# A change to a kernel

A Trainium2 kernel in raw Bass. Each change is traced through the code before it is run; then its result is given, and at the end why.

## The inputs

From the reference program:

~~~python
kernel_name = 'mk_xattn_ffn_d4_seqx_r4_22c72f'
~~~

The reference program's inputs, by name, type and shape:

~~~text
x: float32 [8, 256, 256]
ctx_768: float32 [8, 256, 192]
mask_BxS2_bf1: bool [8, 256]
L0_xattn_Wq: float32 [256, 256]
L0_xattn_Wk: float32 [192, 256]
L0_xattn_Wv: float32 [192, 256]
L0_xattn_Wo: float32 [256, 256]
L0_ffn_Wr: float32 [256, 8]
L0_ffn_W1: float32 [8, 256, 1024]
L0_ffn_W2: float32 [8, 1024, 256]
L1_xattn_Wv: float32 [128, 256]
L1_xattn_bv: float32 [128]
L1_xattn_Wt: float32 [128, 192]
L1_xattn_bt: float32 [128]
L1_ffn_wqkv: float32 [2, 256, 1536]
L1_ffn_q_scale: float32 [2, 64]
L1_ffn_k_scale: float32 [2, 64]
L1_ffn_wo: float32 [2, 512, 256]
L1_ffn_ln_g: float32 [2, 256]
L1_ffn_ln_b: float32 [2, 256]
L1_ffn_w1: float32 [2, 256, 1364]
L1_ffn_b1: float32 [2, 1364]
L1_ffn_w2: float32 [2, 682, 256]
L1_ffn_b2: float32 [2, 256]
L2_xattn_Wq: float32 [256, 256]
L2_xattn_bq: float32 [256]
L2_xattn_Wk: float32 [192, 256]
L2_xattn_bk: float32 [256]
L2_xattn_Wv: float32 [192, 256]
L2_xattn_bv: float32 [256]
L2_xattn_Wo: float32 [256, 256]
L2_xattn_bo: float32 [256]
L2_xattn_scale: float32 [1]
L2_ffn_Wg: float32 [256, 8]
L2_ffn_W1: float32 [8, 256, 1024]
L2_ffn_b1: float32 [8, 1024]
L2_ffn_W2: float32 [8, 1024, 256]
L2_ffn_b2: float32 [8, 256]
L2_ffn_Ws1: float32 [256, 1024]
L2_ffn_bs1: float32 [1024]
L2_ffn_Ws2: float32 [1024, 256]
L2_ffn_bs2: float32 [256]
L3_xattn_Wq: float32 [256, 256]
L3_xattn_Wk: float32 [192, 256]
L3_xattn_Wv: float32 [192, 256]
L3_xattn_Wo: float32 [256, 256]
L3_xattn_bo: float32 [256]
L3_ffn_router_weight: float32 [16, 256]
L3_ffn_router_bias: float32 [16]
L3_ffn_w_gate: float32 [16, 128, 256]
L3_ffn_w_up: float32 [16, 128, 256]
L3_ffn_w_down: float32 [16, 256, 128]
~~~

## The kernel

This version passes the check below. Parts that the changes do not touch are left out, as marked.

~~~python
from contextlib import ExitStack
import numpy as np
import concourse.bass as bass
from concourse import mybir
F32 = mybir.dt.float32
BF16 = mybir.dt.bfloat16
F32R = mybir.dt.float32r
U8, U32, I32 = mybir.dt.uint8, mybir.dt.uint32, mybir.dt.int32
ALU = mybir.AluOpType
ACT = mybir.ActivationFunctionType
AX_X = mybir.AxisListType.X
ds = bass.ds
P = 128
B, S, D = 8, 256, 256
# ... lines 15 to 24 left out
HEADS, HD, SLOT = 16, 16, 32
# ... lines 26 to 31 left out
DEPTH, LH, LD, WIN = 2, 8, 64, 128
# ... lines 33 to 38 left out
qk_put v_proj v_put scored max_put max_turned q_topped scored_T exped weighed summed o_normed o_turned o_put y_done
# ... lines 40 to 83 left out
        self.ps = ctx.enter_context(nc.psum_tensor("ps", [P, 8, 512], F32))
# ... lines 85 to 135 left out
        diff, scaled, both, square = self.diff[at], self.scaled[at], self.sum[at], self.square[at]
# ... lines 137 to 293 left out
                return nc.scalar.activation(dst, src, ACT.Identity, scale=affine[:, 0, k:k + 1], bias=affine[:, 1, k:k + 1])
            for t in range(NT):
                act.wait_ge(*turned(t + 1))
                put_half(c.xT[:, 0, t * P:(t + 1) * P], c.ps[:, t % RING, 0:P], 0)
                n = P - t % 2
                put_half(c.xT[:, 1, t * P + 1:t * P + 1 + n], c.ps[:, t % RING, P:P + n], 1).then_inc(put.sem, 1)
            act.wait_ge(*first_made(1))
            put_half(c.xT[:, 1].rearrange("p (b s) -> p b s", s=S)[:, :, 0], c.ps[:, F_BANK, 0:B], 1)
    stepped.spent(count[0])
    for sgn, n in ((halves, 1), (shifted, 1), (variance, len(NORM_GROUPS)), (powered, len(NORM_GROUPS)),
                   (raised, len(NORM_GROUPS)), (raised_put, len(NORM_GROUPS)), (normed, NT), (turned, NT), (put, NT),
                   (first_set, 1), (first_made, 1)):
        sgn.spent(n)
def xattn_phase(c, tag, masked=False, scale=0.25, biased=False, scale_in=False):
    nc, ctx, dram = c.nc, ExitStack(), c.dram
    names = ("weights_in", "mask_step", "k_proj", "k_put", "k_rest_put", "q_proj", "q_put", "q_rest_put", "dve_step",
             "variance", "powered", "normed", "turned", "xT_put", "v_proj", "v_put", "scored", "max_put",
             "max_turned", "q_topped", "scored_T", "exped", "weighed", "o_put", "o_turned", "inverted", "o_normed",
             "on_turned", "on_put", "y_done", "y_added", "bias_added")
    (loaded, mstep, k_proj, k_put, k_rest, q_proj, q_put, q_rest, stepped, variance, powered, normed, turned, x_put, v_proj, v_put, scored, max_put, max_turned, topped, scored_T, exped, weighed, o_put, o_turned, inverted, o_normed, on_turned, on_put, y_done, y_added, bias_added) = (
        c.sig(n) for n in names)
    k_sent, q_sent, rows_set = c.sig("keys_sent"), c.sig("queries_sent"), c.sig("rows_set")
    k_in = [c.sig("first_keys_in"), c.sig("second_keys_in"), c.sig("third_keys_in")]
    q_in = [c.sig("even_queries_in"), c.sig("odd_queries_in")]
# ... lines 318 to 324 stand in the diff
    ROWS_M = 3 * HD + masked
    MAX_AT = ROWS_M
    ROWS_S = ROWS_M + 1
    K_LOADS = 6 + 2 * masked
    with ctx:
        def sb(name, shape, dt=F32):
            return c.sb("xa_" + name, shape, dt, ctx)
        wq, wk, wv, wo = (sb(n, [P, KD, D]) for n in ("wq", "wk", "wv", "wo"))
        qcol = sb("qcol", [P, KD]) if scale_in else None
        qscale = sb("qscale", [P, 1]) if scale_in else None
        bo = sb("bo", [P, 1, D]) if biased else None
        khl, qhl = sb("khl", [P, 2, KD, S], F32R), sb("qhl", [P, 2, KD, S], F32R)
        ks, qs = sb("ks", [P, K_BUFS, PAIRS, S], F32R), sb("qs", [P, Q_BUFS, PAIRS, S], F32R)
        xs = sb("row", [P, 4, D])
        rstd, var = sb("rstd", [P, NT]), sb("var", [P, NT])
        moments = Moments(c, sb, [P, NT])
        mean = moments.mean
        consts = sb("consts", [1, 2, S])
        va = sb("v", [P, 2, 2, HEADS, SLOT])
        mx, mxT = sb("mx", [P, 2, 2, P]), sb("mxT", [P, 2, S], F32R)
        ot, on, onT = sb("ot", [P, 2, CH, S]), sb("on", [P, 2, D]), sb("onT", [P, KD, S])
        rec = sb("rec", [P, 2, HEADS])
        pT = c.xn[:].rearrange("p a d -> p (a d)").rearrange("p (h k q) -> p h k q", h=SLOTS, k=2)
        if masked:
# ... lines 349 to 375 left out
        def _(sp):
# ... lines 377 to 393 left out
            def stack_keys(b):
                sp.wait_ge(*k_sent(16 * b + 16))
                if b >= K_BUFS:
                    sp.wait_ge(*scored_T(HEADS * (b - K_BUFS + 1)))
                parts = dram["x_keys"][b].rearrange("(a g j r) t -> a j r g t", a=2, g=PAIRS, j=2)
                for j in range(2):
                    for n, part in enumerate((0, 0, 1)):
                        at = 64 * j + HD * n
                        sp.dma_start(ks[at:at + HD, b % K_BUFS].bitcast(F32), parts[part, j]
                                     ).then_inc(k_in[b % 3].sem, 16)
                    if masked:
                        at = 64 * j + 3 * HD
                        sp.dma_start(ks[at:at + 1, b % K_BUFS].bitcast(F32),
                                     mbias[:, b * S:(b + 1) * S].bitcast(F32).unsqueeze(1).to_broadcast([1, PAIRS, S])
                                     ).then_inc(k_in[b % 3].sem, 16)
            def stack_queries(b):
                sp.wait_ge(*q_sent(16 * b + 16))
                if b >= Q_BUFS:
                    sp.wait_ge(*scored_T(HEADS * (b - Q_BUFS + 1)))
                parts = dram["x_queries"][b].rearrange("(a g j r) t -> a j r g t", a=2, g=PAIRS, j=2)
                for j in range(2):
                    for n, part in enumerate((0, 1, 0)):
                        at = 64 * j + HD * n
                        sp.dma_start(qs[at:at + HD, b % Q_BUFS].bitcast(F32), parts[part, j]
                                     ).then_inc(q_in[b % 2].sem, 16)
            if masked:
                sp.wait_ge(*mstep(MSTEPS))
            send_keys(0)
            stack_keys(0)
            send_queries(0)
            stack_queries(0)
            send_keys(1)
            stack_keys(1)
            send_queries(1)
            stack_queries(1)
            send_keys(2)
            stack_keys(2)
            for b in range(B):
                if b + 2 < B:
                    send_queries(b + 2)
                    stack_queries(b + 2)
                if b + 3 < B:
                    send_keys(b + 3)
                    stack_keys(b + 3)
        @block.tensor
# ... lines 439 to 445 stand in the diff
                for k in range(KD):
                    for t in range(2):
                        ins = nc.tensor.transpose(c.ps[:, W_BANK, k * S + t * P:k * S + (t + 1) * P],
                                                  xs[:, 2 * (b % 2) + t, k * P:(k + 1) * P], c.ident[:])
                ins.then_inc(turned.sem, 1)
            def project_keys(b):
                pe.wait_ge(*q_rest(b))
                if b == 2:
                    pe.wait_ge(*v_put(1))
                for ch in range(KD):
                    for k in range(KD):
                        ins = nc.tensor.matmul(c.ps[:, W_BANK, ch * S:(ch + 1) * S], wk[:, k, ch * P:(ch + 1) * P],
                                               c.ctxT[:, k, b * S:(b + 1) * S], start=(k == 0), stop=(k == KD - 1))
                ins.then_inc(k_proj.sem, 1)
            def project_queries(b):
                pe.wait_ge(*x_put(b + 1))
                for ch in range(KD):
                    for k in range(KD):
                        ins = nc.tensor.matmul(c.ps[:, W_BANK, ch * S:(ch + 1) * S], wq[:, k, ch * P:(ch + 1) * P],
                                               c.xT[:, k, b * S:(b + 1) * S], start=(k == 0), stop=(k == KD - 1))
                ins.then_inc(q_proj.sem, 1)
            def project_values(b):
                if b:
                    pe.wait_ge(*k_rest(min(b + 3, B)))
                pe.wait_ge(*q_rest(min(b + 2, B)))
                pe.wait_ge(*v_put(b))
                for kt in range(2):
                    at = b * S + kt * P
                    for k in range(KD):
                        ins = nc.tensor.matmul(c.ps[:, W_BANK, kt * D:(kt + 1) * D], c.ctxT[:, k, at:at + P],
                                               wv[:, k], start=(k == 0), stop=(k == KD - 1))
                ins.then_inc(v_proj.sem, 1)
            def score(b, h, qt):
                r, n = 64 * (h % 2), h // 2
                ins = nc.tensor.matmul(c.ps[:, M_BANK + h % 2, qt * S:(qt + 1) * S],
                                       qs[r:r + ROWS_M, b % Q_BUFS, n, qt * P:(qt + 1) * P],
                                       ks[r:r + ROWS_M, b % K_BUFS, n], start=True, stop=True)
                if qt:
                    ins.then_inc(scored.sem, 1)
            def score_T(b, n, h, kt):
                r = 64 * (h % 2)
                ins = nc.tensor.matmul(c.ps[:, S_BANK + (HEADS * b + n) % 3, kt * S:(kt + 1) * S],
                                       ks[r:r + ROWS_S, b % K_BUFS, h // 2, kt * P:(kt + 1) * P],
# ... lines 489 to 509 stand in the diff
                    pe.wait_ge(*y_added(b - 1))
                else:
                    pe.wait_ge(*o_normed(2 * b - 2))
                for qt in range(2):
                    ins = nc.tensor.transpose(c.ps[:, Y_BANK, qt * P:(qt + 1) * P], mx[:, half, qt], c.ident[:])
                ins.then_inc(max_turned.sem, 1)
            def weigh(b, ch):
                pe.wait_ge(*exped(HEADS * b + HPCH * (ch + 1)))
                pe.wait_ge(*o_put(CH * b + ch))
                if ch == 0:
                    pe.wait_ge(*v_put(b + 1))
                for kt in range(2):
                    for j in range(HPCH):
                        h = ch * HPCH + j
                        ins = nc.tensor.matmul(c.ps[j * SLOT:(j + 1) * SLOT, O_BANK, 0:S], va[:, b % 2, kt, h],
                                               pT[:, h % SLOTS, kt], start=(kt == 0), stop=(kt == 1),
                                               tile_position=(0, j * SLOT))
                ins.then_inc(weighed.sem, 1)
            def turn_out(b, qt):
                pe.wait_ge(*o_put(CH * b + CH))
                if qt:
                    pe.wait_ge(*o_normed(2 * b + 1))
                else:
                    pe.wait_ge(*(topped(2 * b + 4) if b + 1 < B else y_added(b)))
                for ch in range(CH):
                    ins = nc.tensor.transpose(c.ps[:, Y_BANK, ch * P:(ch + 1) * P],
                                              ot[:, b % 2, ch, qt * P:(qt + 1) * P], c.ident[:])
                ins.then_inc(o_turned.sem, 1)
            def turn_back(b):
                pe.wait_ge(*o_normed(2 * b + 2))
                pe.wait_ge(*topped(min(2 * b + 5, 2 * B)))
                for k in range(KD):
                    for qt in range(2):
                        ins = nc.tensor.transpose(c.ps[:, Y_BANK, k * S + qt * P:k * S + (qt + 1) * P],
                                                  on[:, qt, k * P:(k + 1) * P], c.ident[:])
                ins.then_inc(on_turned.sem, 1)
            def output(b):
                pe.wait_ge(*on_put(b + 1))
                for qt in range(2):
                    for k in range(KD):
                        ins = nc.tensor.matmul(c.ps[:, Y_BANK, qt * D:(qt + 1) * D], onT[:, k, qt * P:(qt + 1) * P],
                                               wo[:, k], start=(k == 0), stop=(k == KD - 1))
                ins.then_inc(y_done.sem, 1)
            pe.wait_ge(*loaded(16 * n_loads))
            pe.wait_ge(*mstep(MSTEPS))
            project_keys(0)
            turn_rows(0)
            project_queries(0)
            project_keys(1)
# ... lines 559 to 604 stand in the diff
            turn_back(B - 1)
            output(B - 1)
        @block.scalar
        def _(act):
            bank = c.ps[:, W_BANK].rearrange("p (c t) -> p c t", c=KD)
            def put_rows(b):
                act.wait_ge(*turned(b + 1))
                nc.scalar.copy(c.xT[:, :, b * S:(b + 1) * S], bank).then_inc(x_put.sem, 1)
            def lead_keys(b):
                act.wait_ge(*k_proj(b + 1))
                act.wait_ge(*k_sent(16 * b))
                if masked:
                    ins = nc.scalar.activation(khl[:, 0], bank, ACT.Identity, scale=anyk[:, b:b + 1])
                else:
                    ins = nc.scalar.copy(khl[:, 0], bank)
                ins.then_inc(k_put.sem, 1)
            def lead_queries(b):
                act.wait_ge(*q_proj(b + 1))
                act.wait_ge(*q_sent(16 * b))
                if scale_in:
                    for ch in range(KD):
                        ins = nc.scalar.activation(qhl[:, 0, ch], bank[:, ch], ACT.Identity, bias=qcol[:, ch:ch + 1])
                else:
                    ins = nc.scalar.copy(qhl[:, 0], bank)
                ins.then_inc(q_put.sem, 1)
            def put_values(b):
                act.wait_ge(*v_proj(b + 1))
                act.wait_ge(*weighed(CH * (b - 1)))
                nc.scalar.copy(va[:, b % 2, :, :, 0:HD],
                               c.ps[:, W_BANK].rearrange("p (k h d) -> p k h d", k=2, h=HEADS)).then_inc(v_put.sem, 1)
            def put_maxima(b, half):
                act.wait_ge(*max_turned(2 * b + half + 1))
                act.wait_ge(*max_in[half](32 * b))
                nc.scalar.copy(mxT[0:HALF, half], c.ps[0:HALF, Y_BANK, 0:S]).then_inc(topped.sem, 1)
            def send_maxima(b, half):
                act.wait_ge(*topped(2 * b + half + 1))
                act.dma_start(dram["x_maxima"][b, half], mxT[0:HALF, half].bitcast(F32)
                              ).then_inc(max_sent[half].sem, 16)
            def top_queries(b, half):
                act.wait_ge(*max_sent[half](16 * b + 16))
                for j in range(2):
                    at = 64 * j + MAX_AT
                    act.dma_start(qs[at:at + 1, b % Q_BUFS, 4 * half:4 * half + 4].bitcast(F32),
                                  dram["x_maxima"][b:b + 1, half, 4 * j:4 * j + 4]).then_inc(max_in[half].sem, 16)
            def weights(b, n):
                h = n ^ 1
                act.wait_ge(*scored_T(HEADS * b + n + 1))
                act.wait_ge(*weighed(CH * b + h // HPCH - 1))
                nc.scalar.activation(pT[:, h % SLOTS].rearrange("p k q -> p (k q)"),
                                     c.ps[:, S_BANK + (HEADS * b + n) % 3], ACT.Exp).then_inc(exped.sem, 1)
            def put_o(b, ch):
                act.wait_ge(*weighed(CH * b + ch + 1))
                if ch == 0:
                    act.wait_ge(*o_turned(2 * b - 2))
                nc.scalar.copy(ot[:, b % 2, ch], c.ps[:, O_BANK, 0:S]).then_inc(o_put.sem, 1)
            def put_back(b):
                act.wait_ge(*on_turned(b + 1))
                act.wait_ge(*y_done(b))
                nc.scalar.copy(onT[:].rearrange("p k q -> p (k q)"), c.ps[:, Y_BANK]).then_inc(on_put.sem, 1)
            act.wait_ge(*consts_set(1))
            for j in range(2):
                at = 64 * j + MAX_AT
                act.dma_start(ks[at:at + 1].bitcast(F32).rearrange("p n g s -> p (n g) s"),
                              consts[:, 0:1].to_broadcast([1, K_BUFS * PAIRS, S])).then_inc(rows_set.sem, 16)
                if masked:
                    act.dma_start(qs[at - 1:at].bitcast(F32).rearrange("p n g s -> p (n g) s"),
                                  consts[:, 1:2].to_broadcast([1, Q_BUFS * PAIRS, S])).then_inc(rows_set.sem, 16)
            act.wait_ge(*mstep(MSTEPS))
            lead_keys(0)
            put_rows(0)
            lead_queries(0)
            lead_keys(1)
            put_rows(1)
            lead_queries(1)
            put_values(0)
            put_maxima(0, 0)
# ... lines 681 to 718 stand in the diff
            for half in range(2):
                act.wait_ge(*max_in[half](32 * B))
        @block.vector
        def _(dve):
            bank = c.ps[:, W_BANK].rearrange("p (c t) -> p c t", c=KD)
            chain = Steps(stepped)
            def find_moments(n):
                lo, hi = GROUPS[n]
                if masked:
                    for t in range(lo, hi):
                        ins = tile_stats(c, t)
                    chain.link(dve, ins)
                st, at = c.stats[:, lo:hi], (slice(None), slice(lo, hi))
                chain.link(dve, moments.join(dve, chain, at, (st[:, :, 0, 1], st[:, :, 1, 1]),
                                             (st[:, :, 0, 2], st[:, :, 1, 2]), D // 4, mean[at], moments.total[at]))
                nc.vector.tensor_scalar(var[at], moments.total[at], 1.0 / D, EPS, ALU.mult, ALU.add
                                        ).then_inc(variance.sem, 1)
                count[0] = chain.n
            def normalise_rows(b):
                dve.wait_ge(*powered(1 if 2 * b < GROUPS[0][1] else 2))
                dve.wait_ge(*turned(b - 1))
                for t in range(2):
                    n = 2 * b + t
                    ins = nc.vector.tensor_scalar(xs[:, 2 * (b % 2) + t], c.x[:, n], mean[:, n:n + 1],
                                                  rstd[:, n:n + 1], ALU.subtract, ALU.mult)
# ... lines 744 to 762 left out
            def rest_keys(b):
                dve.wait_ge(*k_put(b + 1))
                if masked:
                    ins = nc.vector.scalar_tensor_tensor(khl[:, 1], bank, anyk[:, b:b + 1], khl[:, 0].bitcast(F32),
                                                         ALU.mult, ALU.subtract)
                else:
                    ins = nc.vector.tensor_tensor(khl[:, 1], bank, khl[:, 0].bitcast(F32), ALU.subtract)
                ins.then_inc(k_rest.sem, 1)
            def rest_queries(b):
                dve.wait_ge(*q_put(b + 1))
                if scale_in:
                    for ch in range(KD):
                        ins = nc.vector.scalar_tensor_tensor(qhl[:, 1, ch], bank[:, ch], qcol[:, ch:ch + 1],
                                                             qhl[:, 0, ch].bitcast(F32), ALU.add, ALU.subtract)
                else:
                    ins = nc.vector.tensor_tensor(qhl[:, 1], bank, qhl[:, 0].bitcast(F32), ALU.subtract)
                ins.then_inc(q_rest.sem, 1)
            def maximum(b, h):
                half, col = h // HALF, 4 * (h % 2) + h % HALF // 2
                dve.wait_ge(*scored(HEADS * b + h + 1))
                if h % HALF == 0:
                    dve.wait_ge(*max_turned(2 * (b - 1) + half + 1))
                nc.vector.tensor_reduce(mx[:, half, :, col],
                                        c.ps[:, M_BANK + h % 2].rearrange("p (t n) -> p t n", t=2), AX_X, ALU.max
                                        ).then_inc(max_put.sem, 1)
            def normalise_out(b, qt):
                dve.wait_ge(*o_turned(2 * b + qt + 1))
                if qt == 0:
                    dve.wait_ge(*on_turned(b))
                heads = c.ps[:, Y_BANK].rearrange("p (h s) -> p h s", h=HEADS)
                nc.vector.reciprocal(rec[:, qt], heads[:, :, HD]).then_inc(inverted.sem, 1)
                dve.wait_ge(*inverted(2 * b + qt + 1))
                nc.vector.tensor_tensor(on[:, qt].rearrange("p (h d) -> p h d", h=HEADS), heads[:, :, 0:HD],
                                        rec[:, qt].unsqueeze(2).to_broadcast([P, HEADS, HD]), ALU.mult
                                        ).then_inc(o_normed.sem, 1)
            def add(b):
                dve.wait_ge(*y_done(b + 1))
                if biased:
                    dve.wait_ge(*bias_added(b + 1))
                xb = c.x[:, 2 * b:2 * b + 2].rearrange("p t d -> p (t d)")
                nc.vector.tensor_tensor(xb, xb, c.ps[:, Y_BANK], ALU.add).then_inc(y_added.sem, 1)
            def measure(b):
                dve.wait_ge(*y_added(b + 1))
                for t in range(2):
                    tile_stats(c, 2 * b + t)
            normalise_rows(0)
            rest_keys(0)
            normalise_rows(1)
            rest_queries(0)
            rest_keys(1)
            find_moments(1)
            rest_queries(1)
            for h in range(HEADS):
                maximum(0, h)
                if h == 11:
                    normalise_rows(2)
# ... lines 819 to 840 stand in the diff
            add(B - 1)
            measure(B - 1)
    loaded.spent(16 * n_loads)
    rows_set.spent(16 * 2 * (1 + masked))
    consts_set.spent(1)
    stepped.spent(count[0])
    for sgn in (variance, powered):
        sgn.spent(len(GROUPS))
    mstep.spent(MSTEPS)
    if biased:
        bias_added.spent(B)
    for sgn in (k_sent, q_sent):
        sgn.spent(16 * B)
    for n in range(3):
        k_in[n].spent(16 * K_LOADS * len(range(n, B, 3)))
    for par in range(2):
        q_in[par].spent(16 * 6 * (B // 2))
        max_sent[par].spent(16 * B)
        max_in[par].spent(32 * B)
    for sgn, n in ((k_proj, 1), (k_put, 1), (k_rest, 1), (q_proj, 1), (q_put, 1), (q_rest, 1),
                   (normed, 1), (turned, 1), (x_put, 1), (v_proj, 1), (v_put, 1), (scored, HEADS),
                   (max_put, HEADS), (max_turned, 2), (topped, 2), (scored_T, HEADS), (exped, HEADS), (weighed, CH),
                   (o_put, CH), (o_turned, 2), (inverted, 2), (o_normed, 2), (on_turned, 1), (on_put, 1), (y_done, 1),
                   (y_added, 1)):
# ... lines 865 to 887 left out
def softmax_router(c, tag, top, weights, slots, rows_back, firsts, passed=None, shared=None):
    nc, ctx = c.nc, ExitStack()
    loaded, made, copied, step_s = c.sig("weights_in"), c.sig("logits"), c.sig("logitsT_put"), c.sig("dve_step")
    shifted, exped, chosen, counted = c.sig("shifted"), c.sig("exped"), c.sig("chosen"), c.sig("counted")
    with ctx:
# ... lines 893 to 899 left out
        before, run = sb("before", [P, 2, NT, E]), sb("run", [P, NT, E])
# ... lines 901 to 928 left out
        def _(act):
# ... lines 930 to 933 left out
            nc.scalar.activation(pr[:].rearrange("p t e -> p (t e)"), v[:].rearrange("p t e -> p (t e)"),
                                 ACT.Exp).then_inc(exped.sem, 1)
# ... lines 936 to 938 left out
        def _(dve):
# ... lines 940 to 947 left out
            dve.wait_ge(*exped(1))
# ... lines 949 to 991 left out
            for n in range(top):
# ... lines 993 to 995 left out
                step.link(dve, nc.vector.tensor_reduce(weights[:, n], gt[:, :, 1], AX_X, ALU.add))
# ... lines 997 to 1000 left out
            if top == 2:
                step.link(dve, nc.vector.tensor_tensor(s[:], weights[:, 0], weights[:, 1], ALU.add))
                step.link(dve, nc.vector.tensor_scalar(s[:], s[:], 1e-9, None, ALU.add))
                step.link(dve, nc.vector.reciprocal(s[:], s[:]))
                step.link(dve, nc.vector.tensor_tensor(weights[:], weights[:],
# ... lines 1006 to 1013 left out
    for sgn in (shifted, exped, chosen, counted):
# ... lines 1015 to 1145 left out
def expert_phases(c, tag):
# ... lines 1147 to 1154 left out
    with ctx:
        weights = c.sb("weights", [P, top, NT], ctx=ctx)
# ... lines 1157 to 1164 left out
        softmax_router(c, tag, top, weights, slots, rows_back, firsts, passed, shared)
# ... lines 1166 to 1180 left out
        def experts(eng, body, after=None, pairs=(0, E // 2)):
# ... lines 1182 to 1240 left out
        def _(dve):
# ... lines 1242 to 1252 left out
            for t in range(NT):
# ... lines 1254 to 1256 left out
                for n in range(top):
# ... lines 1258 to 1260 left out
                    nc.vector.scalar_tensor_tensor(xt, got, weights[:, n, t:t + 1], xt, ALU.mult, ALU.add
# ... lines 1262 to 1285 left out
def grouped_router(c, cw, x_lead, x_less, first):
    nc, ctx = c.nc, ExitStack()
    loaded, made, copied, step_s = c.sig("weights_in"), c.sig("logits"), c.sig("logitsT_put"), c.sig("dve_step")
    scored, lead_put, rest_put = c.sig("exped"), c.sig("x_lead_put"), c.sig("x_rest_put")
    n, per = E3, E3 // NGRP3
    with ctx:
# ... lines 1292 to 1295 left out
        score, choice, hot = sb("score", [P, NT, n]), sb("choice", [P, NT, n]), sb("hot", [P, NT, n])
# ... lines 1297 to 1314 left out
        def _(act):
# ... lines 1316 to 1319 left out
            nc.scalar.activation(score[:].rearrange("p t e -> p (t e)"), c.ps[:, 2, 0:NT * n], ACT.Sigmoid
# ... lines 1321 to 1335 left out
        def _(dve):
# ... lines 1337 to 1339 left out
            step.link(dve, nc.vector.tensor_tensor(choice[:], score[:], bias[:].to_broadcast([P, NT, n]), ALU.add))
# ... lines 1341 to 1366 left out
            step.link(dve, nc.vector.tensor_tensor(hot[:], hot[:], score[:], ALU.mult))
# ... lines 1368 to 1381 left out
def grouped_experts(c):
# ... lines 1383 to 1389 left out
    with ctx:
# ... lines 1391 to 1432 left out
        def following(step, e, par, g, more):
            if g + 1 < NG:
                step(e, par, g + 1)
            elif more:
# ... lines 1437 to 1597 left out
def local_projections(c, d, z, qT, kT, v, t1, t2, wqkv, w_in, fetch):
# ... lines 1599 to 1604 left out
    HALF = LD // 2
    with ctx:
# ... lines 1607 to 1620 left out
        def rotate(engine, eng, step, tt, side):
            a = t1[:, tt, side].rearrange("p (h d) -> p h d", h=LH)
            b = t2[:, tt, side].rearrange("p (h d) -> p h d", h=LH)
            for lo, hi in ((0, HALF), (HALF, LD)):
                src = a[:, :, HALF - lo:HALF - lo + HALF]
                step.mark(engine.tensor_tensor(
                    b[:, :, lo:hi], src, tab[:, side, 1, tt, lo:hi].unsqueeze(1).to_broadcast([P, LH, HALF]), ALU.mult))
# ... lines 1628 to 1651 left out
        def _(pe):
            def turn_rows(i, bank_read):
                pe.wait_ge(*z_staged(i + 1))
                pe.wait_ge(*bank_read)
                for k in range(KD):
                    for tt in range(2):
                        ins = nc.tensor.transpose(c.ps[:, 6, k * S + tt * P:k * S + (tt + 1) * P],
                                                  zst[:, tt, k * P:(k + 1) * P], c.ident[:])
                ins.then_inc(h_turned.sem, 1)
# ... lines 1661 to 1682 left out
            turn_rows(0, h_put(0))
# ... lines 1684 to 1686 left out
            turn_rows(1, h_put(1))
            with pe.Fori(1, B - 1) as i:
# ... lines 1689 to 1691 left out
                turn_rows(i + 1, qk_put(4 * i - 2))
# ... lines 1693 to 1700 left out
        def _(act):
            def put_rows(i):
                act.wait_ge(*h_turned(i + 1))
                act.wait_ge(*qkv_done(2 * i))
                nc.scalar.copy(hs[:, 0, :], c.ps[:, 6, 0:S])
                nc.scalar.copy(hs[:, 1, 1:S], c.ps[:, 6, S:2 * S - 1]).then_inc(h_put.sem, 1)
            def take(i, tt, between=None):
# ... lines 1708 to 1711 left out
                if between is not None:
                    put_rows(between)
# ... lines 1714 to 1721 left out
            put_rows(0)
# ... lines 1723 to 1736 left out
        def _(dve):
            dve.wait_ge(*loaded(32))
            step = Steps(pair_s)
            for side in range(2):
# ... lines 1741 to 1743 left out
                for lo, hi in ((0, HALF), (HALF, LD)):
                    step.mark(nc.vector.tensor_tensor(
                        tab[:, side, 1, :, lo:hi], rope[:, side, 1, :, lo:hi],
                        g[:, HALF - lo:HALF - lo + HALF].unsqueeze(1).to_broadcast([P, 2, HALF]), ALU.mult))
# ... lines 1748 to 1774 left out
def local_weighing(c, d, z, zstats, qT, kT, v, wo, mask, w, w_in):
    nc, ctx, dram = c.nc, ExitStack(), c.dram
    names = ("output_weights_in", "dve_pair", "q_staged", "v_staged", "scored", "max_put", "max_negated", "exped", "inverted",
             "p_normed", "p_turned", "p_put", "weighed", "o_put", "y_done", "y_added")
    (loaded, pair_s, q_staged, v_staged, scored, topped, negated, exped, inverted, p_normed, p_turned, p_put,
# ... lines 1780 to 1782 left out
    with ctx:
# ... lines 1784 to 1793 left out
        def ahead(step, by, i, h, more):
            if h + by < LH:
                step(i, h + by)
            elif more:
# ... lines 1798 to 1813 left out
        def _(pe):
            pe.wait_ge(*pair_s(2))
            def score(i, h):
                r, hc = LD * (h % 2), h // 2
                pe.wait_ge(*q_staged(HC * i + hc + 1))
                pe.wait_ge(*exped(LH * i + h + 1 - AHEAD))
                bank = c.ps[:, 1 + h % AHEAD, :]
                nc.tensor.matmul(bank[:, 0:3 * WIN], identb[:], maskb[:], start=True, stop=False)
                nc.tensor.matmul(bank[:, 0:WIN], qst[r:r + LD, hc, 0:WIN], kst[r:r + LD, hc, 0:WIN],
                                 start=False, stop=False)
                nc.tensor.matmul(bank[:, WIN:3 * WIN], qst[r:r + LD, hc, WIN:S], kst[r:r + LD, hc, :],
                                 start=False, stop=True).then_inc(scored.sem, 1)
# ... lines 1826 to 1832 left out
            def weigh(i, hc):
                pe.wait_ge(*p_put(LH * i + 2 * hc + 2))
                if hc == 0:
                    pe.wait_ge(*v_staged(i + 1))
                    pe.wait_ge(*o_put(2 * i))
                    pe.wait_ge(*added(2 * i))
                for kt, lo in ((0, 0), (1, WIN)):
                    for j in range(2):
                        h = 2 * hc + j
                        out = c.ps[j * LD:(j + 1) * LD, 5 + hc // 2, hc % 2 * S + lo:(hc % 2 + 1) * S]
                        ins = nc.tensor.matmul(out, vst[:, kt, h * LD:(h + 1) * LD],
                                               pT[:, j, 2 * kt * WIN:(2 + kt) * WIN], start=(kt == 0), stop=(kt == 1),
                                               tile_position=(0, j * LD))
                ins.then_inc(weighed.sem, 1)
# ... lines 1847 to 1853 left out
            def head(i, h, more=True, pair=None):
                ahead(score, AHEAD, i, h, more)
                if pair:
                    weigh(*pair)
                turn(i, h)
            def sequence(i, more):
# ... lines 1860 to 1864 left out
                else:
                    weigh(i, LH // 2 - 1)
                output(i)
            for h in range(AHEAD):
                score(0, h)
# ... lines 1870 to 1875 left out
        def _(act):
            def weights(i, h):
                act.wait_ge(*negated(LH * i + h + 1))
                act.wait_ge(*p_turned(LH * i + h + 1 - AHEAD))
                for n, (lo, hi) in enumerate(SPLIT):
                    ins = nc.scalar.activation(pr[:, h % AHEAD, lo:hi], c.ps[:, 1 + h % AHEAD, lo:hi], ACT.Exp,
                                               bias=nm[:, h, n:n + 1], accum_out=rs[:, h, n:n + 1])
                ins.then_inc(exped.sem, 1)
# ... lines 1884 to 1887 left out
            def put_o(i, n):
                act.wait_ge(*weighed(LH // 2 * i + 2 * n + 2))
                act.wait_ge(*y_done(i))
                nc.scalar.copy(ot[:, 2 * n:2 * n + 2].rearrange("p c s -> p (c s)"), c.ps[:, 5 + n, :]
                               ).then_inc(o_put.sem, 1)
            def head(i, h, more=True):
                put(i, h)
                ahead(weights, AHEAD - 2, i, h, more)
            def sequence(i, more):
                for h in range(2, LH):
                    head(i, h, more)
                    if h == LH // 2 + 1:
                        put_o(i, 0)
                put_o(i, 1)
# ... lines 1902 to 1904 left out
            for h in range(AHEAD - 2):
                weights(0, h)
# ... lines 1907 to 1912 left out
        def _(dve):
# ... lines 1914 to 1918 left out
            def maximum(i, h):
                dve.wait_ge(*scored(LH * i + h + 1))
                for n, (lo, hi) in enumerate(SPLIT):
                    ins = nc.vector.tensor_reduce(mx[:, h, n:n + 1], c.ps[:, 1 + h % AHEAD, lo:hi], AX_X, ALU.max)
                ins.then_inc(topped.sem, 1)
                dve.wait_ge(*topped(LH * i + h + 1))
                nc.vector.tensor_scalar(nm[:, h], mx[:, h], -1.0, None, ALU.mult).then_inc(negated.sem, 1)
            def norm(i, h):
                n = LH * i + h + 1
                dve.wait_ge(*exped(n))
# ... lines 1929 to 1934 left out
            def head(i, h, more=True):
                norm(i, h)
                ahead(maximum, AHEAD - 1, i, h, more)
# ... lines 1938 to 1953 left out
            for h in range(AHEAD - 1):
                maximum(0, h)
# ... lines 1956 to 1962 left out
    for sgn, n in ((q_staged, HC), (v_staged, 1), (scored, LH), (topped, LH), (negated, LH), (exped, LH),
# ... lines 1964 to 2240 left out
def kernel(**inputs):
# ... lines 2242 to 2255 left out
    dram["x_maxima"] = nc.dram_tensor("x_maxima", (B, 2, HEADS // 2, S), _mybir.dt.float32, kind="Internal").ap()
# ... lines 2257 to 2259 left out
~~~

## The check

Each version is built for the chip and then run in the instruction-level simulator with its race detector on. The run must end, and the outputs must be finite and agree with the reference within bounds. A version can fail by a data race, a semaphore race, a deadlock, NaN or inf, wrong values, a read of memory that it has not written, or a refusal by the build. The simulator fills memory that was never written with NaN and refuses most reads of bytes that still belong to an earlier tile.

## Change 1, to the kernel above

~~~diff
--- before.py
+++ after.py
@@ -318,7 +318,7 @@
     max_sent = [c.sig("lower_max_sent"), c.sig("upper_max_sent")]
     max_in = [c.sig("lower_max_in"), c.sig("upper_max_in")]
     PAIRS, HALF, CH, HPCH, SLOTS = HEADS // 2, HEADS // 2, 4, 4, 8
-    K_BUFS, Q_BUFS = 4, 3
+    K_BUFS, Q_BUFS, STEPS = 4, 3, HEADS // 2
     GROUPS = ((0, 4), (4, NT))
     consts_set = c.sig("consts_set")
     count = [0]
@@ -439,7 +439,7 @@
         def _(pe):
             def turn_rows(b):
                 pe.wait_ge(*normed(b + 1))
-                if b < 3:
+                if b < 2:
                     pe.wait_ge(*k_rest(b + 1))
                 else:
                     pe.wait_ge(*v_put(b - 1))
@@ -489,21 +489,22 @@
                                        qs[r:r + ROWS_S, b % Q_BUFS, h // 2], start=True, stop=True)
                 if kt:
                     ins.then_inc(scored_T.sem, 1)
-            def step(b, n):
-                if b + 1 < B:
-                    if n == 0:
-                        pe.wait_ge(*k_in[(b + 1) % 3](16 * K_LOADS * ((b + 1) // 3 + 1)))
-                        pe.wait_ge(*q_in[(b + 1) % 2](16 * 6 * ((b + 1) // 2 + 1)))
-                    pe.wait_ge(*max_put(HEADS * (b + 1) + n - 1))
-                if b >= 0:
-                    if n % HALF == 0:
-                        pe.wait_ge(*max_in[n // HALF](32 * b + 32))
-                    pe.wait_ge(*exped(HEADS * b + n - 2))
-                for t in range(2):
+            def step(b, k):
+                for n in (2 * k, 2 * k + 1):
                     if b + 1 < B:
-                        score(b + 1, n, t)
+                        if n == 0:
+                            pe.wait_ge(*k_in[(b + 1) % 3](16 * K_LOADS * ((b + 1) // 3 + 1)))
+                            pe.wait_ge(*q_in[(b + 1) % 2](16 * 6 * ((b + 1) // 2 + 1)))
+                        pe.wait_ge(*max_put(HEADS * (b + 1) + n - 1))
                     if b >= 0:
-                        score_T(b, n, n ^ 1, t)
+                        if n % HALF == 0:
+                            pe.wait_ge(*max_in[n // HALF](32 * b + 32))
+                        pe.wait_ge(*exped(HEADS * b + n - 2))
+                    for t in range(2):
+                        if b + 1 < B:
+                            score(b + 1, n, t)
+                        if b >= 0:
+                            score_T(b, n, n ^ 1, t)
             def turn_maxima(b, half):
                 pe.wait_ge(*max_put(HEADS * b + HALF * (half + 1)))
                 if half:
@@ -559,46 +560,49 @@
             turn_rows(1)
             project_queries(1)
             pe.wait_ge(*rows_set(16 * 2 * (1 + masked)))
-            for n in range(HEADS):
-                step(-1, n)
-                if n == 4:
+            for k in range(STEPS):
+                step(-1, k)
+                if k == 2:
                     project_values(0)
-                elif n == HALF:
+                elif k == 4:
                     turn_maxima(0, 0)
-                elif n == 11:
+                elif k == 5:
                     project_keys(2)
+                elif k == 7:
+                    turn_rows(2)
             for b in range(B):
-                for n in range(HEADS):
-                    step(b, n)
-                    if n == 0 and b + 2 < B:
-                        turn_rows(b + 2)
-                    elif n == 1:
+                for k in range(STEPS):
+                    step(b, k)
+                    if k == 0:
                         turn_maxima(b, 1)
-                    elif n == 2 and b:
-                        weigh(b - 1, CH - 1)
-                    elif n == 4:
-                        if b + 2 < B:
-                            project_queries(b + 2)
+                        if b:
+                            weigh(b - 1, CH - 1)
+                    elif k == 1 and b + 2 < B:
+                        project_queries(b + 2)
+                    elif k == 2:
                         if b:
                             turn_out(b - 1, 0)
-                    elif n == 5:
                         weigh(b, 0)
-                    elif n == 6 and b:
-                        turn_out(b - 1, 1)
-                    elif n == 7 and b + 3 < B:
-                        project_keys(b + 3)
-                    elif n == 9:
+                    elif k == 3:
+                        if b + 3 < B:
+                            project_keys(b + 3)
+                        if b:
+                            turn_out(b - 1, 1)
+                    elif k == 4:
+                        weigh(b, 1)
                         if b + 1 < B:
                             turn_maxima(b + 1, 0)
-                        weigh(b, 1)
-                    elif n == 10 and b:
-                        turn_back(b - 1)
-                    elif n == 11 and b + 1 < B:
-                        project_values(b + 1)
-                    elif n == 12 and b:
+                    elif k == 5:
+                        if b + 1 < B:
+                            project_values(b + 1)
+                        if b:
+                            turn_back(b - 1)
+                    elif k == 6 and b:
                         output(b - 1)
-                    elif n == 13:
+                    elif k == 7:
                         weigh(b, 2)
+                        if b + 3 < B:
+                            turn_rows(b + 3)
             weigh(B - 1, CH - 1)
             turn_out(B - 1, 0)
             turn_out(B - 1, 1)
@@ -681,38 +685,37 @@
             send_maxima(0, 0)
             top_queries(0, 0)
             lead_keys(2)
+            put_rows(2)
             for b in range(B):
-                for n in range(HEADS):
-                    weights(b, n)
-                    if n == 1:
+                for k in range(STEPS):
+                    if k == 6 and b:
+                        put_back(b - 1)
+                    weights(b, 2 * k)
+                    weights(b, 2 * k + 1)
+                    if k == 0:
                         put_maxima(b, 1)
-                    elif n == 2:
                         send_maxima(b, 1)
-                        if b + 2 < B:
-                            put_rows(b + 2)
-                    elif n == 3 and b:
-                        put_o(b - 1, CH - 1)
-                    elif n == 4:
+                        if b:
+                            put_o(b - 1, CH - 1)
+                    elif k == 1 and b + 2 < B:
+                        lead_queries(b + 2)
+                    elif k == 2:
                         top_queries(b, 1)
-                        if b + 2 < B:
-                            lead_queries(b + 2)
-                    elif n == 6:
                         put_o(b, 0)
-                    elif n == 8 and b + 3 < B:
+                    elif k == 3 and b + 3 < B:
                         lead_keys(b + 3)
-                    elif n == 9 and b + 1 < B:
-                        put_maxima(b + 1, 0)
-                    elif n == 10:
+                    elif k == 4:
                         if b + 1 < B:
+                            put_maxima(b + 1, 0)
                             send_maxima(b + 1, 0)
                         put_o(b, 1)
-                    elif n == 11:
-                        if b:
-                            put_back(b - 1)
-                    elif n == 12 and b + 1 < B:
+                    elif k == 5 and b + 1 < B:
+                        put_values(b + 1)
+                    elif k == 6 and b + 1 < B:
                         top_queries(b + 1, 0)
-                        put_values(b + 1)
-                    elif n == 14:
+                    elif k == 7:
+                        if b + 3 < B:
+                            put_rows(b + 3)
                         put_o(b, 2)
             put_o(B - 1, CH - 1)
             put_back(B - 1)
@@ -819,22 +822,24 @@
                 elif h == 13:
                     rest_keys(2)
             for b in range(B):
-                for n in range(HEADS):
+                for k in range(STEPS):
                     if b + 1 < B:
-                        maximum(b + 1, n)
-                    if n == 5 and b:
+                        maximum(b + 1, 2 * k)
+                        maximum(b + 1, 2 * k + 1)
+                    if k == 1 and b + 2 < B:
+                        rest_queries(b + 2)
+                    elif k == 2 and b:
                         normalise_out(b - 1, 0)
-                    elif n == 6 and b + 2 < B:
-                        rest_queries(b + 2)
-                    elif n == 7 and b:
-                        normalise_out(b - 1, 1)
-                    elif n == 9 and b + 3 < B:
-                        rest_keys(b + 3)
-                    elif n == 11 and b + 3 < B:
+                    elif k == 3:
+                        if b + 3 < B:
+                            rest_keys(b + 3)
+                        if b:
+                            normalise_out(b - 1, 1)
+                    elif k == 5 and b + 3 < B:
                         normalise_rows(b + 3)
-                    elif n == 13 and b:
+                    elif k == 6 and b:
                         add(b - 1)
-                    elif n == 15 and b:
+                    elif k == 7 and b:
                         measure(b - 1)
             normalise_out(B - 1, 0)
             normalise_out(B - 1, 1)
~~~

### Trace

1. Hunks in order.
- Constants: `STEPS = HEADS // 2` = 8.
- `turn_rows`: the test `b < 3` becomes `b < 2`. It guards W_BANK, with semaphores k_rest and v_put.
- `step(b, k)` now covers heads 2k and 2k+1. It touches M_BANK, S_BANK, max_put, exped, max_in, k_in and q_in.
- PE lead-in: `project_values(0)` at k=2, `turn_maxima(0, 0)` at k=4, `project_keys(2)` at k=5, and `turn_rows(2)` newly at k=7.
- PE main loop: W_BANK jobs are project_queries(b+2) k=1, project_keys(b+3) k=3, project_values(b+1) k=5, turn_rows(b+3) k=7. Y_BANK and O_BANK jobs are regrouped.
- ACT: `put_rows(2)` moves before the loop and the jobs are regrouped. `put_back` now precedes the weights of k=6.
- DVE: maxima in pairs, with rest_queries, rest_keys, normalise_out, normalise_rows, add and measure regrouped.

2. The `step` body. For b=-1, k=0, n=0 waits for k_in[0] and q_in[0] and `max_put(-1)`, and n=1 waits `max_put(0)`. For k=7, n=15 it waits `max_put(14)`. M_BANK + h%2 is reused every two heads: score(0,15) needs maximum(0,13), which is count 14. The waits per head are unchanged. For b=0, k=4, n=8 needs `max_in[1](32)` and `exped(6)`. S_BANK rotates over 3 slots, so entry 8 reuses entry 5's slot, read by exped count 6. These close.

3. W_BANK in the lead-in, PE order: keys(0), rows(0), queries(0), keys(1), rows(1), queries(1), values(0), keys(2), rows(2). Each writer must follow the readers of its predecessor.
- rows(0): `k_rest(1)`. rows(1): `k_rest(2)`. Both take the `b < 2` branch and follow keys of the same index.
- queries(b): `x_put(b + 1)`, the reader of rows(b).
- keys(1): `q_rest(1)`. values(0): `q_rest(2)`.
- keys(2): `q_rest(2)` and `v_put(1)`, the reader of values(0).
- rows(2): the test is now false for b=2, so the wait is `v_put(b - 1)` = `v_put(1)`. Its predecessor in the bank is keys(2), whose readers are lead_keys(2) (k_put 3) and rest_keys(2) (k_rest 3). `v_put(1)` was already consumed by keys(2), so it adds nothing here.

4. Does something else order rows(2) behind rest_keys(2)? The remaining wait in `turn_rows(2)` is `normed(3)`, incremented by normalise_rows(2). On DVE that comes after maximum(0, 11), while the unchanged `elif h == 13: rest_keys(2)` comes after maximum(0, 13). So normed(3) lies before rest_keys(2). The last PE wait before rows(2) is in step(-1, 7): `max_put(14)` for n=15, incremented by maximum(0, 13). That maximum also precedes rest_keys(2) in the DVE queue. maximum(0, 14), which would give count 15 and follow rest_keys(2), is not awaited. No path leads from k_rest(3) to rows(2) on PE.

5. Does an ACT path order lead_keys(2)? ACT runs put_maxima(0, 0), send_maxima(0, 0), top_queries(0, 0), then lead_keys(2). top_queries waits for `max_sent[0](16)`, a DMA completion, which the Trainium skill puts at about 2 µs fixed. PE after keys(2) runs only steps 6 and 7, which wait on DVE max_put, not on k_put. rest_keys(2) itself waits `k_put(3)`, so DVE holds at h=13 until ACT finishes. Meanwhile max_put(14) is already given, so PE can issue score(0, 15) and then the transposes.

6. Accesses. Writer: `nc.tensor.transpose(c.ps[:, W_BANK, k * S + t * P:...])`, four 128-column blocks covering columns 0 to 511 of the bank. Readers: `nc.scalar.copy(khl[:, 0], bank)` or its scaled form, and the subtraction into khl[:, 1] from `bank`. Same bytes, same bank, all quadrants. The PSUM page says that an engine pair overlapping on one bank × quadrant raises a collision, and the hardware neither arbitrates nor stalls. Even if the copies happened to run earlier, nothing orders rest_keys(2) against the transposes. That is a data race, and if the transposes win, key rest values for b=2 come from normalised rows.

7. Is there a later W_BANK fault? Main loop b=0: queries(2) waits `x_put(3)`; keys(3) waits `q_rest(3)`; values(1) waits `k_rest(4)`, `q_rest(3)`, `v_put(1)`; rows(3) waits `v_put(2)`, the reader of values(1). Middle b=3: keys(6) after queries(5) with `q_rest(6)`, values(4) with `k_rest(7)`, rows(6) with `v_put(5)`. Last trips: for b=5, values(6) uses `k_rest(min(9, 8))` = 8 and `q_rest(min(8, 8))` = 8. For b=6, values(7) follows values(6) and waits `v_put(7)`. Closed; the fault is the single index 2.

8. Could a deadlock precede it? ACT `put_rows(2)` needs turned(3), from PE k=7 of the lead-in, which needs normed(3) from DVE h=11. PE does not wait for an ACT job after put_rows(2) before that. lead_keys(2) needs k_proj(3), issued at k=5. None blocks.
Main loop: ACT at k=6 needs `on_turned(b)` before weights(b, 12). PE turn_back(b-1) is at k=5 and waits `o_normed(2b)` (DVE k=3) and `topped(2b+3)` (ACT k=4). PE step 6 needs exped(16b+10), given by ACT k=4. ACT put_rows(b+3) at k=7 needs PE turn_rows at k=7, which needs DVE k=5 and put_values(b+1) at ACT k=5. PE weigh(b, 0) at k=2 needs `o_put(4b)` from ACT k=0. No cycle.

9. Y_BANK briefly. For b=2: turn_maxima(2, 1) waits y_added(1); turn_out(1, 0) waits topped(6), which here is put_maxima(2, 1), since 2·1+4 = 6. turn_out(1, 1) waits o_normed(3). turn_maxima(3, 0) waits o_normed(4), and turn_back(1) waits topped(7), its reader. output(1) waits on_put(2). Closed.

10. Weighing. The decisive finding is turn_rows(2) after project_keys(2) with `v_put(1)` where k_rest(3) would be needed. It lies in the lead-in, ahead of everything else, and holds for every schedule because no ordering edge exists. The race detector should report it on W_BANK between PE and ACT or DVE. Wrong keys for b=2 would be only a later consequence.

Verdict before the run: it fails with a data race (chance of passing: 3 in 100).

### Result

The version failed with a data race.

~~~text
PsumBankConflict: PSUM bank conflict (core 0): PE WRITE(ps) and the earlier Activation READ(ps) both use PSUM bank 7, partitions 0-31, and nothing orders them: the earlier instruction is Activation instruction #16 and engine PE is only synchronized with Activation instructions through #11.
Prior Instruction I-1953 : ACT Activation wait:S[keys_sent]>=32 out=[dt.float32r@xa_khl_14_set:[[1024, 128], [1, 512]]] in=[dt.float32@ps_set+3584:[[4096, 128], [1, 512]], 0, dt.float32@xa_anyk_37_set+2:[[8, 128], [1, 1]], 0] func=ActivationFunctionType.Identity  update:S[k_put]++1
Current Instruction I-456 :  PE Matmult wait:S[v_put]>=9 out=[dt.float32@ps_set+3584:[[4096, 128], [1, 128]]] in=[dt.float32@eye_5_set+128:[[384, 128], [1, 128]], dt.float32@xa_row_18_set:[[1024, 128], [1, 128]]] start_tensor_calc=True stop_tensor_calc=True is_transpose=True tile_size=(128, 128) tile_position=(0, 0) 
~~~

## Trying a fix

Steps 3 to 6 found it: bank 7 (offset 3584 = 7 · 512) is W_BANK; Activation #16 is `lead_keys(2)` updating k_put, and PE's transpose is `turn_rows(2)` waiting on v_put. Restoring `b < 3` supplies `k_rest(3)`, ordering both readers; later indices already match their predecessors.

~~~diff
--- before.py
+++ after.py
@@ -440,5 +440,5 @@
             def turn_rows(b):
                 pe.wait_ge(*normed(b + 1))
-                if b < 2:
+                if b < 3:
                     pe.wait_ge(*k_rest(b + 1))
                 else:
~~~

`k_rest(3)` comes after `rest_keys(2)`, which itself waited `k_put(3)`, so the transposes follow both readers. The wait closes no cycle: `rest_keys(2)` needs `scored(14)` and `k_proj(3)`, both issued before `turn_rows(2)`, and `lead_keys(2)` precedes `put_rows(2)` on ACT. In the main loop the W_BANK, Y_BANK and O_BANK waits recount cleanly. What remains is a hazard in left-out lines, such as the bias or moment work, that the early stop hid; that risk looks small. Chance of passing: 93 in 100.

The patched version passed the check.

The pass confirms the forecast: with `b < 3` back, no race or deadlock shows in the simulator, and the patched version was not run on a chip. The patch cures the fault: PE now waits for both readers before it transposes. It takes back one line of the change; the regrouped steps and the early `turn_rows(2)` stay. The later indices need no edit.

## Why change 1 failed

The rule that decides it is that two engines may not access one bank × quadrant unordered. It stands in the message and on the Trainium skill's PSUM page, which says that such accesses raise an error when they overlap in time and that colliding reads mostly return wrong data, so a chip is exposed to harm (not run).

Before the change, `if b < 3` made index 2 wait for `k_rest(3)`, and with it for both readers. `project_keys(2)` is the previous user of the bank both before and after the change, so the need to follow its readers did not go away when `turn_rows(2)` moved.

The trace in hindsight. The verdict was right. Steps 3 and 4 decided it: `v_put(1)` adds nothing for `turn_rows(2)`, and neither `normed(3)` nor `max_put(14)` follows `rest_keys(2)`. The message confirms the PE and ACT pair of step 6; the DVE reader is not named.

Step 8 is incomplete in "PE step 6 needs exped(16b+10), given by ACT k=4". That holds for n = 12; n = 13 needs `exped(16b+11)`, from `weights(b, 10)` at ACT k = 5. That still precedes `put_back` at k = 6, so the conclusion stands.

The patched version's pass bears out, for the simulator, what steps 7 to 9 conclude on deadlock and on the later W_BANK and Y_BANK orders.

To carry over. When a job that reuses a PSUM bank moves in the schedule, or the index at which its guard switches is changed, list the bank's previous user for each index near the switch. Then check that the job's wait, or an earlier wait on its engine, comes after every reader of that user's data.
